# A change to a kernel

A Trainium2 kernel in raw Bass. Each change is traced through the code before it is run; then its result is given, and at the end why.

## The inputs

The reference program's inputs, by name, type and shape:

~~~text
L0_attn_x: float32 [8, 512, 128]
L0_attn_ln1_g: float32 [128]
L0_attn_ln1_b: float32 [128]
L0_attn_Wq: float32 [128, 1024]
L0_attn_Wk: float32 [128, 1024]
L0_attn_Wv: float32 [128, 1024]
L0_attn_Wo: float32 [1024, 128]
L0_attn_ln2_g: float32 [128]
L0_attn_ln2_b: float32 [128]
L0_attn_Wf1: float32 [128, 512]
L0_attn_Wf2: float32 [512, 128]
L0_ffn_gate_w: float32 [128, 8]
L0_ffn_gate_b: float32 [8]
L0_ffn_w1: float32 [8, 128, 512]
L0_ffn_b1: float32 [8, 512]
L0_ffn_w2: float32 [8, 512, 128]
L0_ffn_b2: float32 [8, 128]
~~~

## The kernel

This version passes the check below. Parts that the changes do not touch are left out, as marked.

~~~python
from contextlib import ExitStack
import concourse.bass as bass
from concourse import mybir
F32 = mybir.dt.float32
F32R = mybir.dt.float32r
BF16 = mybir.dt.bfloat16
U32 = mybir.dt.uint32
I32 = mybir.dt.int32
ALU = mybir.AluOpType
ACT = mybir.ActivationFunctionType
AX = mybir.AxisListType
P = 128
B, T, D = 8, 512, 128
CH = T // P
H, DH = 16, 64
PAIRS = H // 2
DV1 = DH + 1
# ... lines 18 to 20 left out
TOKENS = B * T
EPS_LN = 1e-5
EPS_DEN = 1e-6
WIDE = 2 * P
REGION = TOKENS + WIDE
# ... lines 26 to 29 left out
YRING = 6
EARLY = 17
DUMMY = TILES - PAIR_ROWS // WIDE
# ... lines 33 to 36 left out
TWO_ROWS = 2 * T * (B - 2)
# ... lines 38 to 40 left out
BY_PE = list(range(2, 10))
READ = 8
def build(nc, x_d, ln1_g, ln1_b, wq_d, wk_d, wv_d, wo_d, ln2_g, ln2_b, wf1_d, wf2_d,
          gate_w, gate_b, w1_d, b1_d, w2_d, b2_d, out_d):
# ... lines 45 to 47 left out
    with ExitStack() as ctx:
        def sb(name, shape, dt=F32):
            return ctx.enter_context(nc.sbuf_tensor(name, shape, dt))
        def sem(name):
            return ctx.enter_context(nc.semaphore(name))
        wq = [sb(f"wq_{k}", [P, H * DH], F32R) for k in ("hi", "lo")]
        wk = [sb(f"wk_{k}", [P, H * DH], F32R) for k in ("hi", "lo")]
        wv = [sb(f"wv_{k}", [P, H * DH], F32R) for k in ("hi", "lo")]
        wo = [sb(f"wo_{k}", [P, PAIRS * D], F32R) for k in ("hi", "lo")]
# ... lines 57 to 64 left out
        periodic = sb("periodic", [P, P + DH])
        ident, exchange = periodic[:, 0:P], periodic[:, DH:DH + P]
        causal = sb("causal", [P, 2, P])
        before = sb("before", [P, P], BF16)
        ones_b = sb("ones_b", [P, P], BF16)
        cols = sb("cols", [P, 4])
        neg_half = sb("neg_half", [P, CH])
        iota_e = sb("iota_e", [P, E])
        gw = sb("gw", [P, E])
        gb = sb("gb", [P, E])
        v_aug = sb("v_aug", [P, CH * H * DV1])
        va = v_aug[:, :].rearrange("p (c h j) -> p c h j", c=CH, h=H)
        w_in = [w2[:, n * 1024:(n + 1) * 1024] for n in range(4)]
        PARTS = [(0, 0, P), (1, 0, P), (2, 0, 512), (0, P, 1024), (1, P, 1024), (2, 512, 1024)]
        hT = [[sb(f"hT{n}_{k}", [P, T], F32R) for k in ("hi", "lo")] for n in range(2)]
        h2T = [sb(f"h2T_{k}", [P, T], F32R) for k in ("hi", "lo")]
        gT = [sb(f"gT_{k}", [P, NF, T], F32R) for k in ("hi", "lo")]
        oT = [sb(f"oT_{k}", [P, T], F32R) for k in ("hi", "lo")]
        state = sb("state", [P, CH - 1, DV1])
        routed = sb("routed", [P, CH, 2, ROW])
        work = sb("work", [P, WORK * T])
# ... lines 86 to 94 left out
        qT = [take(T) for _ in range(2)]
        kT = [take(T) for _ in range(2)]
        ktok = chunks(take(T))
        am_all = take(2 * T).rearrange("p (x s) -> p x s", s=P)
        am = [am_all[:, h * CH:(h + 1) * CH, :] for h in range(2)]
        on = chunks(take(T))
        e_q, e_k = take(T), take(T)
        xln = chunks(take(T))
        xres = chunks(take(T))
        h32 = take(T)
        g32 = [take(T)]
        behind = spot[0]
        g32 = g32 + [take(T)]
        x1_flat = take(T)
        x1 = chunks(x1_flat)
        xx1 = chunks(take(T))
        colT = take(T)
        h232 = take(T)
# ... lines 113 to 116 left out
        xg = [take(2 * ROW, 8 * T if n == 0 else None) for n in range(RING // 2)]
# ... lines 118 to 124 left out
        assert SETTLED + RING == TILES and spot[0] <= 11 * T
        le2 = take(REST * 2 * E, 12 * T).rearrange("p (t e) -> p t e", e=2 * E)
        assert spot[0] <= 13 * T
# ... lines 128 to 130 left out
        assert spot[0] <= 8 * T
        x3_all = take(B * T, ring_end)
        xc = x3_all.rearrange("p (b c d) -> p b c d", b=B, c=CH)
        assert spot[0] <= WORK * T
        z = [v_aug[:, n * 2 * T:(n + 1) * 2 * T] for n in range(4)]
# ... lines 136 to 170 left out
        m32 = sb("m32", [P, MS])
        tidx = sb("tidx", [P, TILES])
        en = sb("en", [P, TILES])
        cx = sb("cx", [P, TILES])
        second = sb("second", [P, TILES])
        tile_e = sb("tile_e", [P, TILES], I32)
        tile_r = sb("tile_r", [P, TILES], I32)
        padi = sb("padi", [P, E], U32)
        pcol = sb("pcol", [P, 1])
        padf = sb("padf", [P, 2 * E, 2])
        u_stats = sb("u_stats", [P, len(UNITS), CH, 6])
        u_mv = sb("u_mv", [P, len(UNITS), CH, 2])
        u_ve = sb("u_ve", [P, len(UNITS), CH])
        u_rs = sb("u_rs", [P, len(UNITS), CH])
        u_nmr = sb("u_nmr", [P, len(UNITS), CH])
        def ps(name, n):
            return ctx.enter_context(nc.psum_tensor(name, [P, n * 512], F32))
        bkA, bkB, bkC = (ps(n, 1)[:, :] for n in ("bank_q", "bank_k", "bank_u"))
        sc_banks = ps("banks_sc", 2)[:, :]
        o_banks = ps("banks_o", 2)[:, :]
        bkY = ps("bank_y", 1)[:, :]
        bkE, bkF = sc_banks[:, 0:512], sc_banks[:, 512:1024]
        bkG, bkH = o_banks[:, 0:512], o_banks[:, 512:1024]
        bank = [bkA, bkB, bkC, bkE, bkF, bkG, bkH, bkY]
# ... lines 195 to 200 stand in the diff
        q_mm, k_mm, v_mm, sc_mm, kt_mm, u_mm, o_mm, ot_mm, wo_mm = (
            sem(n) for n in ("q_mm", "k_mm", "v_mm", "sc_mm", "kt_mm", "u_mm", "o_mm", "ot_mm", "wo_mm"))
        q_relu, q_exp, k_relu, k_exp, v_sb, kt_sb, ot_hi, yT_sb = (
            sem(n) for n in ("q_relu", "q_exp", "k_relu", "k_exp", "v_sb", "kt_sb", "ot_hi", "yT_sb"))
        q_phi, k_phi, a_msk, s_part, s_sb, o_den, o_sb, ot_lo = (
            sem(n) for n in ("q_phi", "k_phi", "a_msk", "s_part", "s_sb", "o_den", "o_sb", "ot_lo"))
        ln_st, ln_mv, ln_ve, ln_r, ln_x = ([sem(f"{a}{n}") for n in range(3)]
                                           for a in ("ln_st", "ln_mv", "ln_ve", "ln_r", "ln_x"))
        f1_mm, yt_mm, h2_mm, ff1_mm, ff2_mm, y2_mm, x3_mm, gate_mm, rank_mm = (
            sem(n) for n in ("f1_mm", "yt_mm", "h2_mm", "ff1_mm", "ff2_mm", "y2_mm", "x3_mm", "gate_mm", "rank_mm"))
        h32_sb, h_hi, h_lo, x1_sb, xx_sb, h232_sb, h2_hi, h2_lo, gelu_sb, g_hi, g_lo = (
            sem(n) for n in ("h32_sb", "h_hi", "h_lo", "x1_sb", "xx_sb", "h232_sb", "h2_hi", "h2_lo", "gelu_sb",
                             "g_hi", "g_lo"))
        y2_sb, s3_sb, x3T_sb, lg_sb, lg_st, ex_sb, tp, rk, cnt_sb, rt_sb, dup_sb, x3_st, sct = (
            sem(n) for n in ("y2_sb", "s3_sb", "x3T_sb", "lg_sb", "lg_st", "ex_sb", "tp", "rk", "cnt_sb", "rt_sb", "dup_sb",
                             "x3_st", "sct"))
        plan, nh_set, pads_dmy, dmy_st, pad_st = (sem(n) for n in ("plan", "nh_set", "pads_dmy", "dmy_st", "pad_st"))
        ld_xg = [sem(f"ld_xg{n}") for n in range(RING)]
        res_st = [sem(f"res_st{n}") for n in range(RING)]
        xt_mm, l1_mm, l2_mm, xt_hi, xt_lo, w1_now_hi, w1_now_lo, ht_a, ht_v, yb_sb, yw_sb = (
            sem(n) for n in ("xt_mm", "l1_mm", "l2_mm", "xt_hi", "xt_lo", "w1_now_hi", "w1_now_lo", "ht_a", "ht_v", "yb_sb", "yw_sb"))
        ld_x3 = sem("ld_x3")
        ld_z = [sem(f"ld_z{u}") for u in range(len(UNITS))]
        z_sum, c_sb, c_mm, c_st, c_mv, c_ve, c_r, c_nm, c_out = (
            sem(n) for n in ("z_sum", "c_sb", "c_mm", "c_st", "c_mv", "c_ve", "c_r", "c_nm", "c_out"))
        out_st = sem("out_st")
        LOW, HIGH = slice(0, DH), slice(DH, P)
# ... lines 228 to 232 left out
        PLAN_CLASSES = PLAN_EARLY + 5
        PLAN_PADS = PLAN_CLASSES + 2
        PLAN_DONE = PLAN_PADS + 16
        HALF = NF // 2
        TP_STEPS = 4
        RK_STEPS = 5
        def applied(u):
            return sum(UNITS[v][2] for v in TURN[:TURN.index(u) + 1])
        def unit_rows(u):
            ub, c, n = UNITS[u]
            return xc[:, ub, c:c + n, :]
        def unit_pairs(u, k):
            ub, c, n = UNITS[u]
            return z[ub][:, c:c + n, k, :]
        def unit_bank(u):
            bk = (bkB, bkY, bkF, bkC, bkE, bkA, bkH, bkG)[BY_PE.index(u)]
            n = UNITS[u][2]
            return bk[:, 0:n * P].rearrange("p (c d) -> p c d", c=n)
        def apart(eng):
            eng.wait_ge(nh_set, 1)
        block = ctx.enter_context(nc.Block())
        @block.sync
        def _(sp):
# ... lines 256 to 266 stand in the diff
            def sequence(b):
                if b > 0:
                    sp.wait_ge(xx_sb, b)
                    load_x(xres, b, ld_xres)
                if b + 2 < B:
                    load_xln(b + 2)
                if b + 2 < E:
                    sp.wait_ge(w1lo, b + 1)
                    sp.dma_start(stage[:, b % 2, :], w1_d[b + 2]).then_inc(ld_stage[b % 2], 16)
                if b > 0:
                    store_x3(b - 1)
            def store_x3(b):
                sp.wait_ge(ln_x[2], b + 1)
                sp.dma_start(by_chunk(x3_d[b * T:(b + 1) * T, :]), routed[:, :, 0, 0:D]).then_inc(x3_st, 16)
            load_xln(1)
            load_x(xres, 0, ld_xres)
            sp.wait_ge(wof_lo, 3)
            for e in range(2):
                sp.dma_start(stage[:, e, :], w1_d[e]).then_inc(ld_stage[e], 16)
            sp.wait_ge(wlo, len(PARTS))
            sp.dma_start(w2[:, :].rearrange("p (e t n) -> p e t n", e=E, t=NF),
                         w2_d.rearrange("e (t p) n -> p e t n", p=P)).then_inc(ld_w2_b1, 16)
            sp.dma_start(b1_cols[:, :].rearrange("p (e f) -> p e f", e=E),
                         b1_d.rearrange("e (f p) -> p e f", p=P), allow_slow_non_contiguous=True).then_inc(ld_w2_b1, 16)
            for b in range(B):
                sequence(b)
            def load_tile(t):
                n = t % RING
                at = sp.value_load(tile_r[0:1, t:t + 1], min_val=0, max_val=E * REGION + (DUMMY - 1) * WIDE)
                if t >= RING:
                    sp.wait_ge(res_st[n], 32 * (t // RING))
                sp.dma_start(xg[n], rows_d[bass.ds(at, WIDE), :].rearrange("(p k) w -> p k w", k=2)
                             ).then_inc(ld_xg[n], 16)
            sp.wait_ge(w1lo, E)
            sp.dma_start(b2_rows, b2_d.rearrange("e f -> (e f)").partition_broadcast(P)).then_inc(ld_b2, 16)
            sp.wait_ge(plan, PLAN_ROWS)
            sp.wait_ge(sct, 16 * 2 * CH * (B - 2))
            sp.wait_ge(k_phi, PAIRS * B)
# ... lines 305 to 308 left out
            sp.wait_ge(plan, PLAN_PADS)
            for e in range(E):
                at = sp.value_load(padi[0:1, e:e + 1], min_val=0, max_val=E * REGION - WIDE)
                sp.dma_start(rows_d[bass.ds(at, WIDE), :].rearrange("(p k) w -> p k w", k=2),
                             pads[:, e, :, :]).then_inc(pad_st, 16)
            load_tile(EARLY - 1)
            sp.wait_ge(plan, PLAN_DONE)
            sp.wait_ge(sct, 16 * 2 * CH * B)
            sp.wait_ge(pad_st, 16 * E)
            sp.wait_ge(dmy_st, 16)
            for t in range(EARLY, TILES):
                load_tile(t)
            def load_unit(u):
                b, c, n = UNITS[u]
                at = 2 * (b * T + c * P)
                sp.dma_start(z[b][:, c:c + n, :, :], res_d[at:at + 2 * n * P, :].rearrange(
                    "(c p k) d -> p c k d", p=P, k=2)).then_inc(ld_z[u], 16)
            def store_unit(u):
                b, c, n = UNITS[u]
                sp.wait_ge(c_out, applied(u))
                sp.dma_start(out_d[b, c * P:(c + n) * P, :].rearrange("(c p) d -> p c d", p=P),
# ... lines 330 to 332 left out
            for n in range(RING):
                sp.wait_ge(res_st[n], 32 * len(range(n, TILES, RING)))
            for u in range(B - 2, len(UNITS)):
                load_unit(u)
            for u in TURN:
                store_unit(u)
            sp.wait_ge(out_st, 16 * len(UNITS))
        @block.tensor
        def _(pe):
            def split3(out, w, wcols, m, mcols, first=True, last=True):
                pe.matmul(out, w[0][:, wcols], m[0][:, mcols], start=first, stop=False)
                pe.matmul(out, w[1][:, wcols], m[0][:, mcols], start=False, stop=False)
                return pe.matmul(out, w[0][:, wcols], m[1][:, mcols], start=False, stop=last)
            def blk(c, n=P):
                return slice(c * n, (c + 1) * n)
            ALLT = slice(0, T)
            def turn(out, src):
                for c in range(CH):
                    mm = pe.transpose(out[:, blk(c)], src(c), ident[:, :])
                return mm
            def q_proj(par, p):
                split3(bkA[:, :], wq, blk(p), hT[par], ALLT).then_inc(q_mm, 1)
            def k_proj(par, p):
                split3(bkB[:, :], wk, blk(p), hT[par], ALLT).then_inc(k_mm, 1)
            def v_proj(par, half, c, bk=bkE):
                h, out = hT[par], bk[:, :]
                pe.matmul(out, h[0][:, blk(c)], wv[0][:, blk(half, 512)], start=True, stop=False)
# ... lines 360 to 367 stand in the diff
                        mm = pe.matmul(bkB[:, blk(c)], xln[:, c, :], exchange, start=True, stop=True)
                mm.then_inc(f1_mm, 1)
            def otr(g):
                pe.wait_ge(o_sb, g + 1)
                turn(bkF, lambda c: on[:, c, :]).then_inc(ot_mm, 1)
            def wo_acc(g):
                p = g % PAIRS
                pe.wait_ge(ot_lo, g + 1)
                if p == 0 and g > 0:
                    pe.wait_ge(yT_sb, g // PAIRS)
                split3(bkY[:, :], wo, blk(p), oT, ALLT, first=(p == 0), last=(p == PAIRS - 1)).then_inc(wo_mm, 1)
            def y_t(b, out):
                pe.wait_ge(yT_sb, b + 1)
                turn(out, lambda c: colT[:, blk(c)]).then_inc(yt_mm, 1)
            def h2_t(b, out):
                pe.wait_ge(ln_x[1], b + 1)
                turn(out, lambda c: x1[:, c, :]).then_inc(h2_mm, 1)
            def ffn1(b, f, out):
                if f == 0:
                    pe.wait_ge(h2_lo, b + 1)
                split3(out[:, :], wf1, blk(f), h2T, ALLT).then_inc(ff1_mm, 1)
            def ffn2(b, out):
                for f in range(NF):
                    pe.wait_ge(g_lo, b * NF + f + 1)
# ... lines 392 to 394 left out
            def y2_t(b, out):
                pe.wait_ge(y2_sb, b + 1)
                turn(out, lambda c: colT[:, blk(c)]).then_inc(y2_mm, 1)
            def x3_t(b, out):
                pe.wait_ge(ln_x[2], b + 1)
                turn(out, lambda c: routed[:, c, 0, 0:D]).then_inc(x3_mm, 1)
            def gate(b, out):
                pe.wait_ge(x3T_sb, b + 1)
                for c in range(CH):
                    mm = pe.matmul(out[:, blk(c, E)], colT[:, blk(c)], gw[:, :], start=True, stop=True)
# ... lines 405 to 416 left out
            HEADS = [slice(h * DH, (h + 1) * DH) for h in range(2)]
            def columns(g):
                b, p = g // PAIRS, g % PAIRS
                pe.wait_ge(kt_sb, g + 1)
                pe.wait_ge(v_sb, 2 * CH * b + (CH if p < PAIRS // 2 else 2 * CH))
                for c in range(CH - 1):
                    for h, hs in enumerate(HEADS):
                        mm = pe.matmul(bkC[hs, blk(c, DV1)], ktok[:, c, hs],
# ... lines 425 to 427 left out
                for c in range(CH):
                    for h in range(2):
                        for rows in HEADS:
                            pe.matmul((bkG, bkH)[h][rows, blk(c, DV1)], am[h][:, c, rows],
                                      va[:, c, 2 * p + h, :], start=(c == 0), stop=False)
            def across(g):
                cur = g % 2
                pe.wait_ge(s_sb, g + 1)
                for c in range(1, CH):
                    if c == 2 and g + 1 < B * PAIRS:
                        pe.wait_ge(v_sb, min(CH + g + 1, 2 * CH * B))
                    for n, rows in enumerate(HEADS):
                        for h, hs in enumerate(HEADS):
                            mm = pe.matmul((bkG, bkH)[h][rows, blk(c, DV1)], qT[cur][hs, blk(2 * c + n, DH)],
                                           state[hs, c - 1, :], start=False, stop=(c == CH - 1))
                mm.then_inc(o_mm, 1)
            def scores(g):
                def part(c, n, queries):
                    at = slice(c * P + queries.start, c * P + queries.stop)
                    for h, hs in enumerate(HEADS):
                        mm = pe.matmul((bkE, bkF)[h][HEADS[n], at], kT[g % 2][hs, blk(2 * c + n, DH)],
                                       qT[g % 2][hs, at], start=True, stop=True)
                    return mm
                for c in range(0, CH, 2):
                    part(c, 0, slice(0, P))
                    part(c + 1, 1, slice(0, P))
# ... lines 454 to 456 left out
            def keys_t(g):
                for c in range(CH - 1):
                    mm = pe.transpose(bkC[:, blk(c)], kT[g % 2][:, blk(c)], ident[:, :])
                mm.then_inc(kt_mm, 1)
            def a_free(g):
                pe.wait_ge(q_phi, min(g + 2, B * PAIRS))
            def b_free(g):
                pe.wait_ge(k_phi, min(g + 2, B * PAIRS))
            def step(b, p):
                g = b * PAIRS + p
                first, last = b == 0, b == B - 1
                nxt = g + 1 < B * PAIRS
                npar, np_ = (g + 1) // PAIRS % 2, (g + 1) % PAIRS
                if g > 0:
                    columns(g - 1)
                    if p == 2 and not first:
                        a_free(g - 1)
                        y_t(b - 1, bkA)
                    if p == 3 and not last:
                        b_free(g - 1)
                        front_t(b + 1)
                    across(g - 1)
                if g == 0:
                    pe.wait_ge(k_phi, 1)
                if g > 1:
                    pe.wait_ge(ot_lo, g - 1)
# ... lines 483 to 488 stand in the diff
                    if p == 3:
                        h2_t(b - 1, bkC)
                    if p == 5:
                        y2_t(b - 1, bkB)
                    if p == 6:
                        x3_t(b - 1, bkB)
                if p == 1 and g > 1:
                    wo_acc(g - 2)
                if nxt:
                    a_read = {2: [(x1_sb, b)], 5: [(y2_sb, b)], 7: [(lg_sb, b)]}.get(p, [])
                    if p == 0 and b > 1:
                        a_read = [(cnt_sb, b)]
                    for what, count in a_read:
# ... lines 502 to 508 stand in the diff
                if nxt:
                    if p == 3 and not last:
                        pe.wait_ge(h32_sb, b + 2)
                    b_read = {5: [(s3_sb, b)], 6: [(x3T_sb, b)]}.get(p, [])
# ... lines 513 to 518 stand in the diff
                if g > 1 and p not in (1, 5, 6):
                    wo_acc(g - 2)
                if p == 3:
                    if not first:
                        pe.wait_ge(h232_sb, b)
                    keys_t(g)
                pe.wait_ge(a_msk, g + 1)
                if g == 0:
                    pe.wait_ge(wlo, 6)
                if p < CH:
                    v_proj(b % 2, 1, p)
                elif not last:
                    pe.wait_ge(h_lo, b + 2)
                    v_proj(1 - b % 2, 0, p - CH)
                if g > 0:
                    otr(g - 1)
                if not first:
                    if p == 3:
                        a_free(g)
                        ffn1(b - 1, 0, bkA)
                        b_free(g)
                        ffn1(b - 1, 1, bkB)
                        pe.wait_ge(v_sb, CH + g + 1)
                        ffn1(b - 1, 2, bkE)
                        pe.wait_ge(ot_lo, g)
                        ffn1(b - 1, 3, bkF)
                    if p == 4:
                        a_free(g)
                        ffn2(b - 1, bkA)
                    if p == 6:
                        a_free(g)
                        gate(b - 1, bkA)
                    if p == 7 and not last:
# ... lines 552 to 557 stand in the diff
            pe.wait_ge(wlo, 1)
            q_proj(0, 0)
# ... lines 560 to 568 stand in the diff
            X, L, Y, R, S = bank[0], bank[2:4], bank[5:7], bank[1], bank[7]
            def expert(t):
                return pe.value_load(tile_e[0:1, t:t + 1], min_val=0, max_val=E - 1)
            def rows_t(t):
                n = t % RING
                if t >= 1:
                    pe.wait_ge(xt_lo, t)
                pe.wait_ge(ld_xg[n], 16 * (t // RING + 1))
                for k in range(2):
                    mm = pe.transpose(X[:, blk(k)], xg[n][:, k, 0:D], ident[:, :])
                mm.then_inc(xt_mm, 1)
            def layer1(t):
                pe.wait_ge(w1_now_hi, t + 1)
                pe.wait_ge(w1_now_lo, t + 1)
                pe.wait_ge(xt_lo, t + 1)
                a = xT[t % 2]
                for f in range(NF):
                    if t >= 1 and f % HALF == 0:
                        pe.wait_ge((ht_a, ht_v)[f // HALF], t)
                    out = L[f // 2][:, blk(f % 2, WIDE)]
                    split3(out, w1_now[t % 2], blk(f), a, slice(0, WIDE)).then_inc(l1_mm, 1)
            def layer2(t):
                if t >= 2:
                    pe.wait_ge(yb_sb, t - 1)
# ... lines 593 to 603 left out
            def unit_sum(u):
                pe.wait_ge(ld_z[u], 16)
                out = unit_bank(u)
                pe.matmul(out, ident[:, :], unit_pairs(u, 0), start=True, stop=False)
                pe.matmul(out, ident[:, :], unit_pairs(u, 1), start=False, stop=False)
                pe.matmul(out, ident[:, :], unit_rows(u), start=False, stop=True).then_inc(c_mm, 1)
            b = B - 1
            def ffn1_three():
                for f, bk in enumerate((bkF, R, S)):
                    ffn1(b, f, bk)
            def ffn1_last():
                pe.wait_ge(gelu_sb, b * NF + 1)
                ffn1(b, NF - 1, bkF)
# ... lines 617 to 623 left out
            g_last = B * PAIRS - 1
# ... lines 625 to 687 left out
        def _(act):
            def copy(out, src):
                return act.activation(out, src, ACT.Copy)
            def y_copy(b):
                act.wait_ge(wo_mm, PAIRS * (b + 1))
                to, at = (a.rearrange("p (c m j) -> p c m j", m=2, j=P) for a in (colT, bkY[:, :]))
                copy(to[:, :, 0, :], at[:, :, 0, :])
                copy(to[:, :, 1, 0:DH], at[:, :, 1, DH:P])
                copy(to[:, :, 1, DH:P], at[:, :, 1, 0:DH]).then_inc(yT_sb, 1)
            def front_scale(b, reuse):
# ... lines 698 to 700 left out
                act.activation(h32, bkB[:, :], ACT.Identity, bias=cols[:, 1:2], scale=cols[:, 0:1]).then_inc(h32_sb, 1)
# ... lines 702 to 704 left out
            def scale2(b, src):
                act.wait_ge(h2_mm, b + 1)
                act.activation(h232, src[:, :], ACT.Identity, bias=cols[:, 3:4], scale=cols[:, 2:3]).then_inc(h232_sb, 1)
# ... lines 708 to 714 left out
            def exp_table():
                act.activation(probe[:, 1:2], probe[:, 0:1], ACT.Exp)
            def y2_copy(b, src):
                act.wait_ge(ff2_mm, b + 1)
                copy(colT, src[:, :]).then_inc(y2_sb, 1)
            def x3_copy(b, src):
                act.wait_ge(x3_mm, b + 1)
                copy(colT, src[:, :]).then_inc(x3T_sb, 1)
# ... lines 723 to 725 left out
            def ot_high(g):
                act.wait_ge(ot_mm, g + 1)
                copy(oT[0][:, :], bkF[:, :]).then_inc(ot_hi, 1)
            def ktok_copy(g):
                act.wait_ge(kt_mm, g + 1)
                copy(ktok[:, 0:CH - 1, :], bkC[:, 0:(CH - 1) * P].rearrange("p (c d) -> p c d", c=CH - 1)
# ... lines 732 to 745 left out
            def v_copy(n, half, c, bk=bkE):
                act.wait_ge(v_mm, n)
                copy(va[:, c, half * 8:(half + 1) * 8, 0:DH],
                     bk[:, :].rearrange("p (h j) -> p h j", h=8)).then_inc(v_sb, 1)
            def step(b, p):
                g = b * PAIRS + p
                first, last = b == 0, b == B - 1
                nxt = g + 1 < B * PAIRS
                if not first:
                    if p == 4:
                        gelus(b - 1, range(NF), (bkA, bkB, bkE, bkF))
                        exp_table()
# ... lines 758 to 770 left out
                if p == 3 and not first:
                    scale2(b - 1, bkC)
                if nxt:
                    q_exps(g + 1)
                if p == 3 and not first:
                    h2_copy(b - 1)
                if nxt:
                    k_exps(g + 1)
                if p < CH:
                    v_copy(g + CH + 1, 1, p)
                elif not last:
                    v_copy(g + CH + 1, 0, p - CH)
                if g > 0:
                    ot_high(g - 1)
                if p == 2:
                    w1_high(b)
                if p == 3:
                    ktok_copy(g)
                if last and p >= CH:
                    act.wait_ge(plan, PLAN_ROWS)
                    for t in (2 * (p - CH), 2 * (p - CH) + 1):
                        e[t] = expert(t)
            e = {}
            def expert(t):
# ... lines 795 to 807 stand in the diff
            act.wait_ge(ld_wq, 16)
            part_high(0)
            act.wait_ge(ld_wk, 16)
            part_high(1)
            act.wait_ge(ld_wv, 16)
            part_high(2)
# ... lines 814 to 827 stand in the diff
                    step(b, p)
            X, L, R, S = bank[0], bank[2:4], bank[1], bank[7]
            b = B - 1
            def rows_hi(t):
                if t >= 2:
                    act.wait_ge(l1_mm, NF * (t - 1))
                act.wait_ge(xt_mm, t + 1)
                copy(xT[t % 2][0][:, :], X[:, 0:WIDE]).then_inc(xt_hi, 1)
            def hidden_relu(t):
                act.wait_ge(l1_mm, NF * t + HALF)
                for f in range(HALF):
                    ins = act.activation(hTe[t % 2][:, f, :], L[0][:, f * WIDE:(f + 1) * WIDE], ACT.Relu,
                                         bias=b1_cols[:, bass.ds(e[t] * NF + f, 1)])
                ins.then_inc(ht_a, 1)
            def w1_stage(t):
                if t >= 2:
                    act.wait_ge(l1_mm, NF * (t - 1))
                copy(w1_now[t % 2][1][:, :], w1[1][:, bass.ds(e[t] * F, F)]).then_inc(w1_now_lo, 1)
                if READ <= t + 1 < TILES and t + 1 != EARLY:
                    e[t + 1] = expert(t + 1)
            def weigh(t):
                n = t % RING
                act.wait_ge(yb_sb, t + 1)
                if t >= YRING:
                    act.wait_ge(res_st[(t - YRING) % RING], 32 * ((t - YRING) // RING + 1))
                for k in range(2):
                    ins = act.activation(yw[t % YRING][:, k, :], yb[t % 2][:, k, :], ACT.Copy, scale=xg[n][:, k, D + 1:D + 2])
                ins.then_inc(yw_sb, 1)
# ... lines 856 to 858 left out
            def apply(u):
                rows = unit_rows(u)
                src = unit_bank(u) if u in BY_PE else rows
                act.wait_ge(c_nm, TURN.index(u) + 1)
                for c in range(UNITS[u][2]):
                    act.activation(rows[:, c, :], src[:, c, :], ACT.Identity, bias=u_nmr[:, u, c:c + 1],
                                   scale=u_rs[:, u, c:c + 1]).then_inc(c_out, 1)
            def load_x3(i):
                act.dma_start(xc[:, i, :, :], x3_d[i * T:(i + 1) * T, :].rearrange("(c p) d -> p c d", p=P)
# ... lines 868 to 872 left out
            ot_high(B * PAIRS - 1)
# ... lines 874 to 890 left out
            gelus(b, (0, 1), (bkF, R))
            weigh(2)
            gelus(b, (2,), (bkF, R, S))
            rows_hi(5)
            hidden_relu(4)
            gelus(b, (NF - 1,), (bkF,) * NF)
# ... lines 897 to 930 left out
                    hidden_relu(t + 1)
                weigh(t)
                if t == EARLY + 1:
                    act.wait_ge(x3_st, 16 * B)
                    act.wait_ge(pad_st, 16 * E)
                if t in late:
                    late[t]()
            for u in TURN:
                apply(u)
        @block.vector
        def _(dve):
            e = {}
            def expert(t):
                return dve.value_load(tile_e[0:1, t:t + 1], min_val=0, max_val=E - 1)
            def f32(ap):
                return ap.bitcast(F32)
            def low(out, whole, high):
                return dve.tensor_tensor(out, whole, f32(high), ALU.subtract)
            def ln_stats(k, src, i):
                for c in range(CH):
                    ins = dve.bn_stats(stats[k][:, c, :], src[:, c, :])
                ins.then_inc(ln_st[k], 1)
                apart(dve)
                dve.wait_ge(ln_st[k], i + 1)
# ... lines 955 to 973 stand in the diff
                low(hT[par][1][:, :], h32, hT[par][0][:, :]).then_inc(h_lo, 1)
            def residual1(b, src):
                dve.wait_ge(yt_mm, b + 1)
                dve.wait_ge(ld_xres, 16 * (b + 1))
                dve.tensor_tensor(x1, bank_chunks(src), xres, ALU.add).then_inc(x1_sb, 1)
            def stats1(b):
                dve.wait_ge(x1_sb, b + 1)
                ln_stats(1, x1, b)
            def norm2(b):
                dve.wait_ge(xx_sb, b + 1)
                ln_apply(1, lambda c: x1[:, c, :], x1, b)
            def low2(b):
                dve.wait_ge(h2_hi, b + 1)
                dve.wait_ge(h232_sb, b + 1)
                low(h2T[1][:, :], h232, h2T[0][:, :]).then_inc(h2_lo, 1)
            def g_high(b, fs):
                for f in fs:
                    dve.wait_ge(gelu_sb, b * NF + f + 1)
                    dve.tensor_copy(gT[0][:, f, :], g32[f]).then_inc(g_hi, 1)
            def residual2(b, src):
                dve.wait_ge(y2_mm, b + 1)
                dve.tensor_tensor(xx1, bank_chunks(src), xx1, ALU.add).then_inc(s3_sb, 1)
            def stats2(b):
                dve.wait_ge(s3_sb, b + 1)
                ln_stats(2, xx1, b)
            def norm3(b):
                ln_apply(2, lambda c: routed[:, c, 0, 0:D], xx1, b)
            def logits(b, src):
                dve.wait_ge(gate_mm, b + 1)
                dve.tensor_tensor(lg[:, :, :], src[:, 0:CH * E].rearrange("p (c e) -> p c e", c=CH),
                                  gb[:, :].unsqueeze(1).broadcast_to([P, CH, E]), ALU.add
# ... lines 1005 to 1010 left out
            def top2(b):
                apart(dve)
                dve.wait_ge(ex_sb, b + 1)
                for c in range(CH):
                    ins = dve.max(top[:, c, :], pe_[:, c, :])
                ins.then_inc(tp, 1)
                apart(dve)
                dve.wait_ge(tp, TP_STEPS * b + 1)
                for c in range(CH):
                    ins = dve.max_index(topi[:, c, :], top[:, c, :], pe_[:, c, :])
# ... lines 1021 to 1023 left out
                for k in range(2):
                    ins = dve.tensor_tensor(onehot[:, k, :, :],
                                            topi[:, :, k:k + 1].broadcast_to([P, CH, E]),
                                            iota_e[:, :].unsqueeze(1).broadcast_to([P, CH, E]), ALU.is_equal)
                ins.then_inc(tp, 1)
# ... lines 1029 to 1032 left out
            def place(b, src):
                dve.wait_ge(rank_mm, b + 1)
                dve.tensor_tensor(rank[:, :, :], src[:, 0:CH * E].rearrange("p (c e) -> p c e", c=CH),
# ... lines 1036 to 1038 left out
                dve.tensor_tensor(base[:, :], src[:, CH * E:(CH + 1) * E], base[:, :], ALU.add).then_inc(cnt_sb, 1)
# ... lines 1040 to 1042 left out
                dve.tensor_scalar(dest[:, :, :], dest[:, :, :], float(2 * T), None, ALU.add).then_inc(rk, 1)
# ... lines 1044 to 1055 left out
            def ot_low(g):
                dve.wait_ge(ot_hi, g + 1)
                low(oT[1][:, :], bkF[:, :], oT[0][:, :]).then_inc(ot_lo, 1)
# ... lines 1059 to 1064 left out
            def normalise(g):
# ... lines 1066 to 1069 left out
                dve.tensor_scalar(den4, o4[:, :, :, DH], EPS_DEN, None, ALU.max).then_inc(o_den, 1)
# ... lines 1071 to 1073 left out
                dve.tensor_tensor(on.rearrange("p c (h j) -> p h c j", h=2), o4[:, :, :, 0:DH],
                                  rden[:, :].rearrange("p (h c) -> p h c", h=2).unsqueeze(3).broadcast_to(
                                      [P, 2, CH, DH]), ALU.mult).then_inc(o_sb, 1)
            def states(g):
                dve.wait_ge(u_mm, g + 1)
                for c in range(CH - 1):
                    u = bkC[:, c * DV1:(c + 1) * DV1]
                    if c == 0:
                        ins = dve.tensor_copy(state[:, 0, :], u)
                    else:
                        ins = dve.tensor_tensor(state[:, c, :], u, state[:, c - 1, :], ALU.add)
                    if c < CH - 2:
                        ins.then_inc(s_part, 1)
                        dve.wait_ge(s_part, 2 * g + c + 1)
                ins.then_inc(s_sb, 1)
# ... lines 1089 to 1091 left out
            def step(b, p):
                g = b * PAIRS + p
                first, last = b == 0, b == B - 1
                nxt = g + 1 < B * PAIRS
# ... lines 1096 to 1160 left out
            def then(ins):
                planned[0] += 1
                ins.then_inc(plan, 1)
# ... lines 1164 to 1174 left out
            def rows_of(lt, at, n):
                then(dve.tensor_reduce(cx[:, 0:n], lt, AX.X, ALU.add))
                then(dve.tensor_tensor(cx[:, 0:n], tidx[:, 0:n], cx[:, 0:n], ALU.subtract))
                if at > 0:
# ... lines 1179 to 1183 left out
                then(dve.scalar_tensor_tensor(out=tile_r[:, at:at + n], in0=en[:, 0:n], scalar=float(REGION),
                                              in1=cx[:, 0:n], op0=ALU.mult, op1=ALU.add))
                then(dve.tensor_scalar(tile_e[:, at:at + n], en[:, 0:n], float(E - 1), None, ALU.min))
# ... lines 1187 to 1219 left out
                then(dve.tensor_scalar(padi[:, :], base[:, :], pcol[:, 0:1], None, ALU.add))
                assert planned[0] == PLAN_PADS, planned
            dve.memset(start[:, 2 * E:2 * E + 1], 0.0)
            dve.memset(probe[:, :], 0.0)
            dve.memset(neg_half[:, :], -0.5).then_inc(nh_set, 1)
            dve.memset(den[:, :], 1.0).then_inc(cnt_sb, 1)
            dve.memset(va[:, :, :, DH:DV1], 1.0).then_inc(cst_dve, 1)
            def part_low(n):
                m, a, z_ = PARTS[n]
                dve.wait_ge(whi, n + 1)
                w = (wq, wk, wv)[m]
                low(w[1][:, a:z_], w_in[m][:, a:z_], w[0][:, a:z_]).then_inc(wlo, 1)
            def v_first(c, bk):
                dve.wait_ge(v_mm, c + 1)
                dve.tensor_copy(va[:, c, 0:8, 0:DH], bk[:, :].rearrange("p (h j) -> p h j", h=8)).then_inc(v_sb, 1)
            front_stats(0)
            front_apply(0)
            for n in range(3):
                part_low(n)
            front_low(0, 0)
            part_low(3)
            dve.wait_ge(cst, CST_ALL)
            dve.tensor_scalar(base[:, :], iota_e[:, :], float(REGION), None, ALU.mult)
# ... lines 1243 to 1249 stand in the diff
            for b in range(B):
                for p in range(PAIRS):
                    step(b, p)
            X, L, Y, R, S = bank[0], bank[2:4], bank[5:7], bank[1], bank[7]
            b = B - 1
            def rows_lo(t):
                dve.wait_ge(xt_hi, t + 1)
                low(xT[t % 2][1][:, :], X[:, 0:WIDE], xT[t % 2][0][:, :]).then_inc(xt_lo, 1)
            def w1_stage(t):
                if t >= 2:
                    dve.wait_ge(l1_mm, NF * (t - 1))
                dve.tensor_copy(w1_now[t % 2][0][:, :], w1[0][:, bass.ds(e[t] * F, F)]).then_inc(w1_now_hi, 1)
                if READ <= t + 1 < TILES and t + 1 != EARLY:
                    e[t + 1] = expert(t + 1)
            def hidden_relu(t):
                dve.wait_ge(l1_mm, NF * (t + 1))
                for f in range(HALF, NF):
                    ins = dve.tensor_scalar(hTe[t % 2][:, f, :], L[1][:, (f - HALF) * WIDE:(f - HALF + 1) * WIDE],
                                            b1_cols[:, bass.ds(e[t] * NF + f, 1)], 0.0, ALU.add, ALU.max)
                ins.then_inc(ht_v, 1)
            def bias2(t):
                if t >= 2:
                    dve.wait_ge(yw_sb, t - 1)
# ... lines 1273 to 1294 left out
            def unit_stats(u):
# ... lines 1296 to 1300 left out
                for c in range(n):
                    ins = dve.bn_stats(u_stats[:, u, c, :], rows[:, c, :])
                ins.then_inc(c_st, 1)
                apart(dve)
                dve.wait_ge(c_st, nth)
                for c in range(n):
                    ins = dve.bn_aggr(u_mv[:, u, c, :], u_stats[:, u, c, :])
                ins.then_inc(c_mv, 1)
# ... lines 1309 to 1315 left out
            g_last = B * PAIRS - 1
# ... lines 1317 to 1415 left out
        def _(pool):
# ... lines 1417 to 1431 left out
            def duplicate(b):
                nth = count(b + 1)
                apart(pool)
                pool.wait_ge(ln_x[2], nth)
# ... lines 1436 to 1452 left out
            pool.wait_ge(nh_set, 1)
            n = [0]
            def then(ins, wait=True):
                n[0] += 1
                ins.then_inc(cst, 1)
# ... lines 1458 to 1460 left out
            then(pool.affine_select(out=ident[:, :], in_=ident[:, :], compare_op=ALU.not_equal, fill=1.0, base=0,
                                    pattern=[[-1, P]], channel_multiplier=1), False)
            then(pool.affine_select(out=periodic[:, P:P + DH], in_=periodic[:, P:P + DH], compare_op=ALU.not_equal,
                                    fill=1.0, base=0, pattern=[[-1, DH]], channel_multiplier=1), False)
# ... lines 1465 to 1468 left out
            then(pool.affine_select(out=causal[:, 1, LOW], in_=causal[:, 1, LOW], compare_op=ALU.is_ge, fill=1.0,
                                    base=DH - 1, pattern=[[0, DH]], channel_multiplier=-1), False)
            then(pool.affine_select(out=causal[:, 1, HIGH], in_=causal[:, 1, HIGH], compare_op=ALU.is_ge, fill=0.0,
                                    base=-DH, pattern=[[0, DH]], channel_multiplier=1), False)
# ... lines 1473 to 1492 left out
            def split_rest(n, w, src):
                pool.tensor_copy(w[0][:, :], src).then_inc(wof_hi, 1)
                pool.wait_ge(wof_hi, n + 1)
                pool.tensor_tensor(w[1][:, :], src, w[0][:, :].bitcast(F32), ALU.subtract).then_inc(wof_lo, 1)
            pool.wait_ge(ld_wo, 16)
            split_rest(0, wo, w_in[3])
            pool.wait_ge(ld_stage[0], 16)
            split_rest(1, wf1, stage[:, 0, :])
            def sequence(b):
                def paced(c):
                    if b > 1:
                        pool.wait_ge(sc_mm, b * PAIRS + c + 1)
# ... lines 1505 to 1567 left out
def kernel(**inputs):
# ... lines 1569 to 1577 left out
    args.append(nc.dram_tensor("out", (B, T, D), F32, kind="ExternalOutput").ap())
# ... lines 1579 to 1581 left out
~~~

## The check

Each version is built for the chip and then run in the instruction-level simulator with its race detector on. The run must end, and the outputs must be finite and agree with the reference within bounds. A version can fail by a data race, a semaphore race, a deadlock, NaN or inf, wrong values, a read of memory that it has not written, or a refusal by the build. The simulator fills memory that was never written with NaN and refuses most reads of bytes that still belong to an earlier tile. The race detector takes semaphore waits and drains, with what follows from them, as order. Queue order serves between TensorE's matmuls and transposes, except in the row-tile case below; on another engine it does not order a compute instruction's write after an earlier compute instruction's read, whatever the distance. It also counts as data races, when nothing orders them, two engines on one PSUM bank and 32-partition quadrant, reads included; two matmuls from different row tiles of one tiling mode into one bank and quadrant; and two Pool instructions in which different Q7 cores both read or both write the same 16 partitions, the cores being counted from each operand's start partition. A wait on an engine's compute instruction covers its earlier compute instructions. Most reads of SBUF or PSUM bytes last written under another tensor's name are refused, padding included.

## Change 1, to the kernel above

~~~diff
--- before.py
+++ after.py
@@ -195,6 +195,7 @@
         ld_stage = [sem(f"ld_stage{n}") for n in range(2)]
         ld_wq, ld_wk, ld_wv, ld_wo, ld_cols, ld_gate, ld_w2_b1, ld_b2 = (
             sem(n) for n in ("ld_wq", "ld_wk", "ld_wv", "ld_wo", "ld_cols", "ld_gate", "ld_w2_b1", "ld_b2"))
+        ld_rest = [sem(f"ld_rest_{w}") for w in ("wq", "wk", "wv")]
         wof_hi, wof_lo = sem("wof_hi"), sem("wof_lo")
         ld_xln, ld_xres = sem("ld_xln"), sem("ld_xres")
         cst, cst_dve, whi, wlo, w1hi, w1lo = (sem(n) for n in ("cst", "cst_dve", "whi", "wlo", "w1hi", "w1lo"))
@@ -256,11 +257,19 @@
             def load_x(tile, b, done):
                 sp.dma_start(tile, by_chunk(x_d[b])).then_inc(done, 16)
             load_x(xln, 0, ld_xln)
-            sp.dma_start(w_in[0], wq_d).then_inc(ld_wq, 16)
-            sp.dma_start(w_in[1], wk_d).then_inc(ld_wk, 16)
+            sp.dma_start(w_in[0][:, 0:P], wq_d[:, 0:P]).then_inc(ld_wq, 16)
+            sp.dma_start(w_in[1][:, 0:P], wk_d[:, 0:P]).then_inc(ld_wk, 16)
+            sp.dma_start(w_in[0][:, P:H * DH], wq_d[:, P:H * DH]).then_inc(ld_rest[0], 16)
+            sp.dma_start(w_in[1][:, P:H * DH], wk_d[:, P:H * DH]).then_inc(ld_rest[1], 16)
+            sp.dma_start(w_in[3].rearrange("p (t n) -> p t n", t=PAIRS),
+                         wo_d.rearrange("(t p) n -> p t n", p=P)).then_inc(ld_wo, 16)
             sp.dma_start(stage[:, 0, :], wf1_d).then_inc(ld_stage[0], 16)
             sp.dma_start(stage[:, 1, :].rearrange("p (t n) -> p t n", t=NF),
                          wf2_d.rearrange("(t p) n -> p t n", p=P)).then_inc(ld_stage[1], 16)
+            sp.dma_start(cols[:, 2:3], ln2_g.rearrange("(p o) -> p o", o=1)).then_inc(ld_gate, 16)
+            sp.dma_start(cols[:, 3:4], ln2_b.rearrange("(p o) -> p o", o=1)).then_inc(ld_gate, 16)
+            sp.dma_start(gw[:], gate_w).then_inc(ld_gate, 16)
+            sp.dma_start(gb[:], gate_b.partition_broadcast(P)).then_inc(ld_gate, 16)
             def load_xln(b):
                 sp.wait_ge(f1_mm, b)
                 load_x(xln, b, ld_xln)
@@ -360,8 +369,8 @@
                 pe.matmul(out, h[1][:, blk(c)], wv[0][:, blk(half, 512)], start=False, stop=False)
                 pe.matmul(out, h[0][:, blk(c)], wv[1][:, blk(half, 512)], start=False, stop=True).then_inc(v_mm, 1)
             def front_t(b):
-                pe.wait_ge(ln_x[0], b + 1)
                 for c in range(CH):
+                    pe.wait_ge(ln_x[0], c + 1 if b == 0 else CH + b)
                     if c % 2 == 0:
                         mm = pe.transpose(bkB[:, blk(c)], xln[:, c, :], ident)
                     else:
@@ -483,6 +492,8 @@
                 if p == 4 and not first:
                     pe.wait_ge(gelu_sb, b * NF)
                 scores(g)
+                if g == 0:
+                    v_proj(0, 0, CH - 1, bkY)
                 if p != 3:
                     keys_t(g)
                 if not first:
@@ -502,7 +513,7 @@
                         if not first:
                             pe.wait_ge(what, count)
                     if g == 0:
-                        pe.wait_ge(wlo, 5)
+                        pe.wait_ge(wlo, 4)
                     q_proj(npar, np_)
                 if p in (5, 6):
                     wo_acc(g - 2)
@@ -513,6 +524,8 @@
                     for what, count in b_read:
                         if not first:
                             pe.wait_ge(what, count)
+                    if g == 0:
+                        pe.wait_ge(wlo, 5)
                     k_proj(npar, np_)
                 if g == 2:
                     pe.wait_ge(wof_lo, 1)
@@ -552,6 +565,8 @@
                         a_free(g)
                         ranks(b - 1, bkA)
             pe.wait_ge(cst, 3)
+            for bk in (bkE, bkF):
+                turn(bk, lambda c: ident)
             front_t(0)
             pe.wait_ge(cst, CST_ALL)
             pe.wait_ge(h_lo, 1)
@@ -560,9 +575,8 @@
             pe.wait_ge(wlo, 2)
             k_proj(0, 0)
             pe.wait_ge(wlo, 3)
-            for c in range(CH):
-                v_proj(0, 0, c, (bkC, bkE, bkF, bkG)[c])
-            pe.wait_ge(v_sb, CH)
+            for c in range(CH - 1):
+                v_proj(0, 0, c, (bkC, bkG, bkH)[c])
             for b in range(B):
                 for p in range(PAIRS):
                     step(b, p)
@@ -795,13 +809,10 @@
                 return act.value_load(tile_e[0:1, t:t + 1], min_val=0, max_val=E - 1)
             act.dma_start(cols[:, 0:1], ln1_g.rearrange("(p o) -> p o", o=1)).then_inc(ld_cols, 16)
             act.dma_start(cols[:, 1:2], ln1_b.rearrange("(p o) -> p o", o=1)).then_inc(ld_cols, 16)
-            act.dma_start(w_in[2], wv_d).then_inc(ld_wv, 16)
-            act.dma_start(cols[:, 2:3], ln2_g.rearrange("(p o) -> p o", o=1)).then_inc(ld_gate, 16)
-            act.dma_start(cols[:, 3:4], ln2_b.rearrange("(p o) -> p o", o=1)).then_inc(ld_gate, 16)
-            act.dma_start(w_in[3].rearrange("p (t n) -> p t n", t=PAIRS),
-                          wo_d.rearrange("(t p) n -> p t n", p=P)).then_inc(ld_wo, 16)
-            act.dma_start(gw[:], gate_w).then_inc(ld_gate, 16)
-            act.dma_start(gb[:], gate_b.partition_broadcast(P)).then_inc(ld_gate, 16)
+            act.dma_start(w_in[2][:, 0:T], wv_d[:, 0:T]).then_inc(ld_wv, 16)
+            act.dma_start(w_in[2][:, T:2 * T], wv_d[:, T:2 * T]).then_inc(ld_rest[2], 16)
+            act.wait_ge(nh_set, 1)
+            exp_table()
             def part_high(n):
                 m, a, z_ = PARTS[n]
                 copy((wq, wk, wv)[m][0][:, a:z_], w_in[m][:, a:z_]).then_inc(whi, 1)
@@ -814,14 +825,17 @@
             act.wait_ge(ld_cols, 16 * 2)
             front_scale(0, False)
             front_high(0, 0)
+            act.wait_ge(ld_rest[0], 16)
             part_high(3)
             q_exps(0)
             k_exps(0)
+            act.wait_ge(ld_rest[1], 16)
             part_high(4)
+            act.wait_ge(cst_dve, 1)
+            v_copy(3, 0, 2, bkH)
+            act.wait_ge(ld_rest[2], 16)
             part_high(5)
-            act.wait_ge(cst_dve, 1)
-            for c in (2, 3):
-                v_copy(c + 1, 0, c, (bkC, bkE, bkF, bkG)[c])
+            v_copy(4, 0, 3, bkY)
             act.wait_ge(ld_gate, 16 * 4)
             for b in range(B):
                 for p in range(PAIRS):
@@ -955,19 +969,20 @@
                 for c in range(CH):
                     ins = dve.bn_aggr(mv[k][:, c, :], stats[k][:, c, :])
                 ins.then_inc(ln_mv[k], 1)
-            def ln_apply(k, out, src, i):
+            def ln_apply(k, out, src, i, each=False):
                 dve.wait_ge(ln_r[k], i + 1)
                 for c in range(CH):
                     ins = dve.tensor_scalar(out(c), src[:, c, :], mv[k][:, c, 0:1], rstd[k][:, c:c + 1],
                                             ALU.subtract, ALU.mult)
-                ins.then_inc(ln_x[k], 1)
+                    if each or c == CH - 1:
+                        ins.then_inc(ln_x[k], 1)
             def bank_chunks(bk):
                 return bk[:, :].rearrange("p (c d) -> p c d", c=CH)
             def front_stats(b):
                 dve.wait_ge(ld_xln, 16 * (b + 1))
                 ln_stats(0, xln, b)
             def front_apply(b):
-                ln_apply(0, lambda c: xln[:, c, :], xln, b)
+                ln_apply(0, lambda c: xln[:, c, :], xln, b, each=(b == 0))
             def front_low(b, par):
                 dve.wait_ge(h_hi, b + 1)
                 dve.wait_ge(h32_sb, b + 1)
@@ -1243,7 +1258,7 @@
             q_phis(0, 0)
             v_first(0, bkC)
             k_phis(0, 0)
-            v_first(1, bkE)
+            v_first(1, bkG)
             part_low(4)
             part_low(5)
             dve.wait_ge(dmy_st, 16)
~~~

### Trace

1. The diff, hunk by hunk.
   - New semaphores `ld_rest[0..2]`.
   - SP: wq and wk load in two column pieces each (`ld_wq`/`ld_wk`, then `ld_rest[0]`/`[1]`). The wo load and four small loads (`cols[:,2:4]`, `gw`, `gb`) come over from ACT.
   - PE `front_t`: the `ln_x[0]` wait moves inside the chunk loop, with counts c+1 or CH+b.
   - PE step 0: `v_proj(0,0,3,bkY)` after `scores(0)`.
   - PE: the `wlo` wait before `q_proj` drops to 4, and a wait for 5 is added before `k_proj`.
   - PE start: eight transposes of `ident` into bkE and bkF. The first v chunks go to bkC, bkG, bkH, and `pe.wait_ge(v_sb, CH)` goes.
   - ACT: wv loads in two pieces, an early `exp_table()` after `nh_set`, `ld_rest` waits, and `v_copy(3,..,bkH)` and `v_copy(4,..,bkY)`.
   - DVE: `ln_apply` with `each`, and `v_first(1, bkG)`.

2. Semaphore space. The printed names sum to roughly 130 plus 2*RING; three more likely still fit among the 256 on the core, of which some are reserved. RING's own line is left out.

3. Weight pieces. Does each `part_high(n)` read only loaded columns? `PARTS` is wq 0:128, wk 0:128, wv 0:512, then wq 128:1024, wk 128:1024, wv 512:1024. Parts 0 to 2 follow `ld_wq`, `ld_wk`, `ld_wv` at 16, which are now exactly those columns (T = 512). Part 3 follows `ld_rest[0]`, part 4 `ld_rest[1]`, part 5 `ld_rest[2]`. Each semaphore has a single DMA, so 16 means that all of it has landed, as the Trainium skill's DMA page requires. `part_low(n)` on DVE reads the same `w_in` columns after `whi` n+1, which ACT raises after its DMA wait. Covered.

4. Moved loads. `ld_gate` gets four DMAs of 16, and ACT still waits `16 * 4`, the full sum, so mixed completions cannot pass early. `ld_wo` has one DMA, awaited by Pool before `split_rest(0, ...)`. None of them waits in SP, and all stand before `load_xln(1)`, the first SP wait. The later w2 load that overwrites `w_in` still waits `wof_lo` 3 and `wlo` 6.

5. Early `exp_table()`. Who writes `probe`? DVE does `dve.memset(probe[:, :], 0.0)`, then `memset(neg_half)` with `nh_set`. A wait on `nh_set` covers the earlier memset, so both the read of column 0 and the write of column 1 are ordered. The function is defined above its call.

6. `ln_x[0]` counts. Sequence 0 gives 4 increments, and each later one gives 1. After sequence b the total is 4+b. `front_t(0)` waits 1, 2, 3, 4 before chunks 0 to 3; `front_t(1)` waits 5; `front_t(7)` waits 11 = 4+7. All are DVE increments in program order. Chunk c of `xln` is written by DVE before increment c+1, so PE reads chunk 0 while DVE writes chunk 1, in different bytes. The fourth wait precedes `f1_mm`, so `load_xln(1)` stays ordered after all of `front_apply(0)`. `ln_apply(1,..)` and `(2,..)` keep one increment. No other printed wait uses `ln_x[0]`.

7. Warm-up transposes. `ident` is read under `pe.wait_ge(cst, 3)`, the same wait under which `front_t(0)` uses ident and exchange. Output goes to bkE and bkF, 4 x 128 fp32 columns = one 2 KiB bank each. Do they clash with `scores(0)`, whose K=64 matmuls write those banks in another tiling mode? Before it PE waits `k_phi` 1. That comes from DVE's `k_phis(0,0)`, behind ACT's `k_exps(0)`, behind `k_proj(0,0)`, which PE issued after the warm-up. The wait therefore covers the transposes. `scores` uses `start=True` and nobody reads the identity data.

8. Removed `v_sb` wait, bank by bank.
   - bkC: chunk 0 is read by DVE `v_first(0, bkC)`; the next PE write is `keys_t(0)` in step 0. Is that ordered? DVE issues `q_phis(0, 0)`, `v_first(0, bkC)`, `k_phis(0, 0)`. `k_phi` 1 is raised after `v_first(0)` and covers it. Closed by the `g == 0` wait.
   - bkG and bkH: chunks 1 and 2, read by DVE `v_first(1, bkG)` and ACT `v_copy(3, 0, 2, bkH)`. The next PE writes are in `columns(0)` at g = 1, behind `pe.wait_ge(v_sb, 4)`.
   - bkY: chunk 3, read by `v_copy(4, 0, 3, bkY)`. The next write is `wo_acc(0)` at g = 2, after that same `v_sb` wait.
   - bkE and bkF: no v chunk of the first half remains in them.
   DVE and ACT read different banks at all times here, so there is no collision.

9. Can `v_sb` >= 4 be met by a wrong set of increments? DVE gives two, ACT gives copies 3 and 4, then copy 5 from step 0. Copy 5 needs `v_mm` 5, which PE issues after `pe.wait_ge(wlo, 6)`. `wlo` 6 comes from `part_low(5)`, which stands after `v_first(1, bkG)` on DVE. So both DVE increments precede the third ACT one, and any four are the right four. `across(0)` waits 5, and copy 6 needs `v_mm` 6, issued later by PE. No semaphore race.

10. `wlo` thresholds. `q_proj` at g = 0 uses `blk(1)`, columns 128:256 of wq: part 3, `wlo` 4. `k_proj` uses the same columns of wk: part 4, `wlo` 5. Its wait comes directly before `k_proj`. The second half of wv waits 6. Are bkA and bkB free? `k_phi` 1 follows both DVE phis of pair 0 and the ACT passes they consume. The bodies of `q_phis` and `k_phis` are left out; their calls are printed in this order.

11. Deadlock. ACT: part 4, `v_copy(3)` needs `v_mm` 3 (PE after `wlo` 3), part 5, `v_copy(4)` needs `v_mm` 4. PE gives `v_mm` 4 after `k_phi` 1 and `scores(0)`, before its waits on `wlo` 4 and 5. `k_phi` 1 needs `k_exps(0)`, already behind ACT, and `v_first(0)`, which needs only `v_mm` 1. DVE then runs `v_first(1)` (`v_mm` 2), `part_low(4)` (`whi` 5) and `part_low(5)` (`whi` 6, after `v_copy(3)` only). Nothing there waits on `v_mm` 4. No cycle.

12. `v_copy` data. `cst_dve` is awaited before the first ACT copy. va columns 0:64 and the ones column are different bytes. `v_proj(0,0,3)` reads `hT[0]`, rewritten only for sequence 2, and wv's first half, ready at `wlo` 3.

13. Weighing. No fault was found. The riskiest new access is `keys_t(0)` writing bkC without the old `v_sb` wait; the DVE order `v_first(0, bkC)`, `k_phis(0, 0)` together with PE's `pe.wait_ge(k_phi, 1)` closes it. The next is the mixed `v_sb` count, closed by `wlo` 6. What remains is an unseen user of `ln_x[0]` in the left-out lines. The forecast is a pass.

Verdict before the run: it passes the check (chance of passing: 90 in 100).

### Result

The version passed the check. It also gave the right result on a Trainium2 chip.

## Why change 1 passed

A near version failed with a semaphore race:

~~~text
SemaphoreRace: Activation (I-9175) waits for semaphore $102 ld_wq >= 16, which can be met by SP (I-53) (incremented it to 16) and also by SP (I-55) (incremented it to 32): on hardware the wait may pass after either.
~~~

From that version to this one:

~~~diff
--- before.py
+++ after.py
@@ -196,4 +196,5 @@
         ld_wq, ld_wk, ld_wv, ld_wo, ld_cols, ld_gate, ld_w2_b1, ld_b2 = (
             sem(n) for n in ("ld_wq", "ld_wk", "ld_wv", "ld_wo", "ld_cols", "ld_gate", "ld_w2_b1", "ld_b2"))
+        ld_rest = [sem(f"ld_rest_{w}") for w in ("wq", "wk", "wv")]
         wof_hi, wof_lo = sem("wof_hi"), sem("wof_lo")
         ld_xln, ld_xres = sem("ld_xln"), sem("ld_xres")
@@ -259,6 +260,6 @@
             sp.dma_start(w_in[0][:, 0:P], wq_d[:, 0:P]).then_inc(ld_wq, 16)
             sp.dma_start(w_in[1][:, 0:P], wk_d[:, 0:P]).then_inc(ld_wk, 16)
-            sp.dma_start(w_in[0][:, P:H * DH], wq_d[:, P:H * DH]).then_inc(ld_wq, 16)
-            sp.dma_start(w_in[1][:, P:H * DH], wk_d[:, P:H * DH]).then_inc(ld_wk, 16)
+            sp.dma_start(w_in[0][:, P:H * DH], wq_d[:, P:H * DH]).then_inc(ld_rest[0], 16)
+            sp.dma_start(w_in[1][:, P:H * DH], wk_d[:, P:H * DH]).then_inc(ld_rest[1], 16)
             sp.dma_start(w_in[3].rearrange("p (t n) -> p t n", t=PAIRS),
                          wo_d.rearrange("(t p) n -> p t n", p=P)).then_inc(ld_wo, 16)
@@ -565,4 +566,6 @@
                         ranks(b - 1, bkA)
             pe.wait_ge(cst, 3)
+            for bk in (bkE, bkF):
+                turn(bk, lambda c: ident)
             front_t(0)
             pe.wait_ge(cst, CST_ALL)
@@ -807,6 +810,6 @@
             act.dma_start(cols[:, 0:1], ln1_g.rearrange("(p o) -> p o", o=1)).then_inc(ld_cols, 16)
             act.dma_start(cols[:, 1:2], ln1_b.rearrange("(p o) -> p o", o=1)).then_inc(ld_cols, 16)
-            for at in (slice(0, T), slice(T, 2 * T)):
-                act.dma_start(w_in[2][:, at], wv_d[:, at]).then_inc(ld_wv, 16)
+            act.dma_start(w_in[2][:, 0:T], wv_d[:, 0:T]).then_inc(ld_wv, 16)
+            act.dma_start(w_in[2][:, T:2 * T], wv_d[:, T:2 * T]).then_inc(ld_rest[2], 16)
             act.wait_ge(nh_set, 1)
             exp_table()
@@ -823,13 +826,13 @@
             front_scale(0, False)
             front_high(0, 0)
-            act.wait_ge(ld_wq, 16 * 2)
+            act.wait_ge(ld_rest[0], 16)
             part_high(3)
             q_exps(0)
             k_exps(0)
-            act.wait_ge(ld_wk, 16 * 2)
+            act.wait_ge(ld_rest[1], 16)
             part_high(4)
             act.wait_ge(cst_dve, 1)
             v_copy(3, 0, 2, bkH)
-            act.wait_ge(ld_wv, 16 * 2)
+            act.wait_ge(ld_rest[2], 16)
             part_high(5)
             v_copy(4, 0, 3, bkY)
~~~

The split loads were the easiest place to break. Each of wq, wk and wv now arrives in two DMAs, and ACT starts on the first piece: `part_high(0)` runs after `act.wait_ge(ld_wq, 16)`, while the wq rest may still be in flight.

The near version put both wq pieces on `ld_wq` and waited for 16, then 32. Its message says that the wait for 16 can be met by SP I-53 or I-55; these are likely the head and the rest of wq, the two SP loads that raised `ld_wq` there.

The Trainium skill's DMA page gives the chip's reason. Up to 16 engines finish independently, so increments of two DMAs in flight can add up to 16 before the first has fully landed. `part_high(0)` could then read bytes of `w_in[0][:, 0:P]` that had not arrived. `ld_wk` and `ld_wv` had the same pattern; the run stopped at `ld_wq`, so those two are not run.

Here `ld_rest[0]`, `ld_rest[1]` and `ld_rest[2]` carry the rests, awaited before `part_high(3)`, `part_high(4)` and `part_high(5)`. Each of these six semaphores has one DMA, so 16 has one meaning. `ld_gate` still takes four DMAs, but its only printed wait is for the whole sum, `16 * 4`, which no subset reaches.

The trace in hindsight. The forecast was right. Step 3 decided it: "Each semaphore has a single DMA, so 16 means that all of it has landed" is the point on which the near version failed, and step 4 rightly cleared `ld_gate` by its full sum. Step 13 ranks `keys_t(0)` as the riskiest access instead; its closing wait on `k_phi` holds. Recounted, 4+7 = 11 for `front_t(7)`, `v_sb` 4 for `columns(0)` and `wlo` 4, 5 and 6 all agree with the code.

Steps 7, 8, 10 and 11 rest in part on the left-out bodies of `q_phis`, `k_phis`, `q_exps` and `k_exps`; step 6 left unseen users of `ln_x[0]` open. The simulator pass settles these for its check, and the separate chip run gave the right result.

To carry over. When one load is split so that a consumer can start on the first piece, check that the early wait's semaphore receives, besides that piece's DMA, only increments that the waiting engine already knows to have landed, or that are ordered after the wait or after that DMA's increments; a semaphore shared by DMAs in flight that nothing orders with each other or with the wait is sound only for a wait on their full sum.
